# A change to a kernel

A Trainium2 kernel in raw Bass. Each change is traced through the code before it is run; then its result is given, and at the end why.

## The inputs

From the reference program:

~~~python
kernel_name = 'mk_prb_d2_jaxref_r4_fd5a7d'
~~~

The reference program's inputs, by name, type and shape:

~~~text
L0_attn_x: float32 [8, 512, 256]
L0_attn_W_DQ: float32 [128, 16]
L0_attn_W_UQ: float32 [16, 128]
L0_attn_W_DKV: float32 [256, 16]
L0_attn_W_UKV: float32 [32, 256]
L0_attn_W_QR: float32 [64, 16]
L0_attn_W_KR: float32 [64, 16]
L0_attn_W_O: float32 [16, 16]
L0_attn_q_norm_w: float32 [16]
L0_attn_k_norm_w: float32 [16]
L0_ffn_router_weight: float32 [8, 256]
L0_ffn_router_bias: float32 [8]
L0_ffn_gate_up_proj: float32 [8, 1024, 256]
L0_ffn_gate_up_proj_bias: float32 [8, 1024]
L0_ffn_down_proj: float32 [8, 256, 512]
L0_ffn_down_proj_bias: float32 [8, 256]
L1_attn_Wq: float32 [256, 256]
L1_attn_Wk: float32 [256, 256]
L1_attn_Wv: float32 [256, 256]
L1_attn_Wo: float32 [256, 256]
L1_ffn_ln1_w: float32 [256]
L1_ffn_ln2_w: float32 [256]
L1_ffn_Wq: float32 [256, 256]
L1_ffn_Wk: float32 [256, 64]
L1_ffn_Wv: float32 [256, 64]
L1_ffn_Wo: float32 [256, 256]
L1_ffn_Wr: float32 [256, 8]
L1_ffn_Wg: float32 [8, 256, 512]
L1_ffn_Wu: float32 [8, 256, 512]
L1_ffn_Wd: float32 [8, 512, 256]
~~~

## The kernel

This version passes the check below. Parts that the changes do not touch are left out, as marked.

~~~python
from contextlib import ExitStack
import numpy as np
import concourse.bass as bass
from concourse import mybir
P = 128
F32 = mybir.dt.float32
F32R = mybir.dt.float32r
BF16 = mybir.dt.bfloat16
I32 = mybir.dt.int32
ALU = mybir.AluOpType
ACT = mybir.ActivationFunctionType
AX = mybir.AxisListType
RMAX = bass.bass_isa.ReduceOp.max
B, T, D = 8, 512, 256
H, HD = 16, 16
HKV = 4
E, F = 8, 512
NT = T // P
DC = D // P
FC = F // P
NP = H // 2
NTOK = B * T
CHOICES = (4, 2)
TS = 256
XR = D + E
BLOCKS = NTOK // TS + 1
PAD_BLOCKS = 16
ROWS = (E * BLOCKS + PAD_BLOCKS) * TS
GU, DN = DC * 2 * F, FC * D
GB = 2 * GU + 16
TABLE = 80
TILES = tuple(NTOK * k // TS + E - 1 for k in CHOICES)
FIRST_TILE = (0, TILES[0])
PIECES = (15, 6)
SPANS = tuple((a, a - -6 * t // n) for a, t, n in zip((21, 138), TILES, PIECES))
FIRST_GATHERS = 55
# ... lines 37 to 42 stand in the diff
MASKED = -1.0e30
LN_EPS, QK_EPS, RMS_EPS = 1e-5, 1.1920929e-07, 1e-5
# ... lines 45 to 53 left out
PT_AT = {0: 0, 2: 512, 3: 768, 1: 896}
# ... lines 55 to 67 left out
        self.at, self.count, self.former, self.place = {}, {}, {}, {}
# ... lines 69 to 73 left out
        self.at[name], self.count[name], self.place[name] = self.uses, self.by[engine], bank
# ... lines 75 to 82 left out
class Area:
    def __init__(self, nc, at):
        self.nc, self.at = nc, at
    def __call__(self, name, shape, dt=F32):
        size = 2 if dt == BF16 else 4
        for n in shape[1:]:
            size *= n
        made = self.nc.alloc_sbuf_tensor_at(name, shape, dt, offset=self.at)
        self.at += -(-size // 32) * 32
        return made
# ... lines 93 to 100 left out
def build(nc, dram, outs, ctx):
# ... lines 102 to 112 left out
    wu_dram = [nc.dram_tensor(f"wu{i}_scratch", [E, P, GB], F32).ap() for i in range(2)]
    wd_dram = [nc.dram_tensor(f"wd{i}_scratch", [E, P, 2 * DN], F32).ap() for i in range(2)]
# ... lines 115 to 130 left out
    first = sb("first", [P, E])
# ... lines 132 to 140 left out
    V = [sb(f"V{i}", [P, NT, H, HD + 1]) for i in range(2)]
# ... lines 142 to 147 left out
        def new(name):
            s = nc.alloc_semaphore(f"{name}_{nc.next_id()}")
            made.append(s)
            return s
# ... lines 152 to 181 left out
        before = taken[:, 0:32].rearrange("p (t e) -> p t e", e=E)
# ... lines 183 to 230 left out
    def compact_slots(dve, chain, layer, scratch, tabled):
        k = CHOICES[layer]
        own = slots[layer][:, 0:B * NT, :].rearrange("p n k -> p (n k)")
        n, at, beyond, move = (scratch[name] for name in ("n", "at", "beyond", "move"))
# ... lines 235 to 243 left out
        dve.tensor_copy(running[:, :], first[:, :]).then_inc(tabled, 1)
        dve.wait_ge(tabled, 4)
    def pipeline(kinds, its, mems, em=None, boot=None, general=False):
        new, done = sem_maker()
# ... lines 248 to 251 left out
        def loc(n):
            return n - start[kinds[n]]
# ... lines 254 to 259 left out
        plan = {}
# ... lines 261 to 276 left out
        def layer_of(s):
            return int(s >= FIRST_TILE[1])
# ... lines 279 to 310 left out
        if em:
# ... lines 312 to 317 left out
            cleared, tabled, padded = new("cleared"), new("tabled"), new("padded")
            acc_in, extra_in, extra_out, added_one = ([new(f"acc_in{i}") for i in range(4)], new("extra_in"),
# ... lines 320 to 325 stand in the diff
                new("r_comb"), new("r_w"), new("r_slot"), [new(f"scattered{i}") for i in range(4)])
            added = [new(f"added{i}") for i in range(4)]
# ... lines 328 to 334 left out
        tail_units = [(b + i, k) for b in range(0, B, 2) for k in range(CHOICES[1]) for i in range(2)]
        tail_pairs = range(ends_at[1], steps)
        tail_plan = {G: tail_units[len(tail_units) * i // len(tail_pairs):len(tail_units) * (i + 1) // len(tail_pairs)]
                     for i, G in enumerate(tail_pairs)} if em else {}
# ... lines 339 to 344 stand in the diff
                      for i in range(len(FIRST_SCATTERS))} if em else {}
        def routes(G, lag):
            b, odd = divmod(G - lag, 2)
            return em is not None and odd == 0 and 0 <= b < B
        block = nc.Block()
        with block as block:
            @block.tensor
            def _(pe):
# ... lines 353 to 409 left out
                def experts(G, q, some=slice(None)):
                    for what, s, i in plan[G][q][some]:
                        if what == "gate":
                            up(s, i, 0)
                        elif what == "up":
                            up(s, i, 1)
                        else:
                            down(s, i)
                def scores(which, G, units):
# ... lines 419 to 421 left out
                    side = 0 if which == "q" else 1
# ... lines 423 to 428 left out
                    for u in units:
# ... lines 430 to 437 left out
                        for n, (j, blk, first, width) in enumerate(unit):
                            begin = n == 0 and (bare or masks_last)
# ... lines 440 to 457 left out
                def project(n, t):
                    kind = kinds[n]
                    pe.wait_ge(x_act, X.count[f"Tx{n}.1"])
                    tok, w = slice(P * t, P * (t + 1)), mems[kind]["w"]
                    if kind == "mla":
                        for c, part in enumerate("ab"):
                            bank = take(f"proj{n}.{t}{part}", "act")
                            pe.matmul(bank[:, :], xT[:, c, tok], w[:, :, :].rearrange("p m o -> p (m o)"),
# ... lines 466 to 471 stand in the diff
                    for c in range(DC):
                        mm = pe.matmul(bank[:, 0:cols], xT[:, c, tok], w[:, c, 0:cols], start=(c == 0), stop=(c == 1))
                    mm.then_inc(x_full, 1)
                    if kind == "spm":
# ... lines 476 to 495 left out
                def outputs(G):
                    n, p = divmod(G, NP)
                    pt = mems[kinds[n]]["pt"]
                    if G in plan:
                        pe.wait_ge(pt_ready, 4 * (1 + sorted(plan).index(G)))
# ... lines 501 to 685 left out
                def fold():
                    dq, uq, dkv, ukv, kr, qr, wo = (boot["f"][name] for name in ("dq", "uq", "dkv", "ukv", "kr", "qr", "wo"))
# ... lines 688 to 698 left out
                    pe.matmul(ps[:, 48:64], boot["f"]["av"][:, :], wo[:, :], start=True, stop=True).then_inc(products, 1)
# ... lines 700 to 725 left out
            def _(sp):
                def load_rows(n):
                    i = loc(n)
                    if kinds[n] == "gqa":
                        for side in range(2):
                            sp.wait_ge(gathered[side], 32 * CHOICES[0] * (i + 1))
# ... lines 732 to 748 left out
                def load_x(s):
                    own = s - FIRST_TILE[layer_of(s)]
# ... lines 751 to 755 left out
                def load_up(s, m):
                    own = s - FIRST_TILE[layer_of(s)]
                    cols = slice(GU * m, GU if m == 0 else GB)
                    if s >= 2:
                        sp.wait_ge(u_full, 2 * (s - 2) + m + 1)
                        if m == 1:
# ... lines 762 to 767 stand in the diff
                def load_down(s):
                    own = s - FIRST_TILE[layer_of(s)]
# ... lines 770 to 772 left out
                    sp.dma_start(em["dn"][s % 2][:, :].bitcast(F32), wd_dram[layer_of(s)][e]).then_inc(dn_in[s % 2], 16)
                def store_y(s):
                    sp.wait_ge(y_used, 2 * (s + 1))
                    sp.dma_start(ys_blocks[s - FIRST_TILE[layer_of(s)]], em["yb"][s % 2][:, :, :]).then_inc(y_out[s % 2], 16)
                def experts(G, q, some=slice(None)):
                    for what, s, i in plan[G][q][some]:
                        if what == "up" and i == 0 and s == FIRST_TILE[layer_of(s)]:
                            load_x(s + 2)
                        if what == "up" and s + 2 < tiles_to(s):
                            load_up(s + 2, i)
                        if what == "up" and i == 1 and s + 3 < tiles_to(s):
                            load_x(s + 3)
                        if what == "down" and i == 1:
                            if s + 2 < tiles_to(s):
                                load_down(s + 2)
                            store_y(s)
                def load_router():
                    for to, name in ((ro["wr"], "wr0"), (ro["rb"], "rb0"), (ro["db"], "db0")):
                        sp.dma_start(to[tuple(slice(None) for _ in to.shape)], dram[name]).then_inc(router_in, 16)
                    sp.dma_start(ro["extra"][:, :, 0:8], dram["gub"]).then_inc(extra_in, 16)
                    sp.dma_start(ro["extra"][:, :, 8:16], dram["c_hot"]).then_inc(extra_in, 16)
# ... lines 794 to 797 left out
                def store_extra():
                    sp.wait_ge(added_one, 1)
                    for i in range(2):
                        sp.dma_start(wu_dram[i][:, :, 2 * GU:GB].rearrange("e p c -> p e c"),
                                     ro["extra"][:, :, :]).then_inc(extra_out, 16)
                def store_blanks(some):
                    sp.wait_ge(blank, 1)
                    for n in some:
                        sp.dma_start(xs_blocks[E * BLOCKS + n], ro["empty"][:, :, :]).then_inc(blanks_out, 16)
                def load_raw(e):
                    if e:
# ... lines 809 to 814 stand in the diff
                    return frm.bitcast(F32).rearrange("p (m n) -> p m n", m=2)
                def store_raw(e):
                    sp.wait_ge(r_lo, 3 * (e + 1))
                    for part, side in (("hi", 0), ("lo", 1)):
                        frm = ro[part][e % 2]
                        sp.dma_start(halves(wu_dram[0][e], side), by_half(frm[:, 0:GU])).then_inc(r_stored[e % 2], 16)
                        sp.dma_start(wd_dram[0][e][:, DN * side:DN * (side + 1)],
                                     frm[:, GU:GU + DN].bitcast(F32)).then_inc(r_stored[e % 2], 16)
# ... lines 823 to 828 left out
                def load_parts(i):
                    if i:
                        sp.wait_ge(lo_ready, 3 * i)
                    else:
                        for side in range(2):
                            sp.wait_ge(y_out[side], layer_done[0][side])
                    mem = mems["gqa"]
                    sp.dma_start(mem["raw"][:, 0:GU], dram["gu1"][i]).then_inc(raw_in, 16)
                    sp.dma_start(mem["raw"][:, GU:GU + DN], dram["dn1"][i]).then_inc(raw_in, 16)
                def store_parts(i):
                    mem = mems["gqa"]
                    sp.wait_ge(lo_ready, 3 * (i + 1))
                    for part, side in (("hi", 0), ("lo", 1)):
                        sp.dma_start(halves(wu_dram[1][i], side), by_half(mem[part][:, 0:GU])).then_inc(parts_out, 16)
                        sp.dma_start(wd_dram[1][i][:, DN * side:DN * (side + 1)],
                                     mem[part][:, GU:GU + DN].bitcast(F32)).then_inc(parts_out, 16)
                def load_sparse_weights(n):
# ... lines 846 to 848 left out
                    sp.dma_start(mem["w"][:, :, :], dram["w_spm"]).then_inc(w_in, 16)
                    sp.dma_start(mem["keep"][:, :, :], dram["c_keep"]).then_inc(w_in, 16)
                def load_sparse_out(n):
                    sp.wait_ge(x_full, X.full(f"Y{n}.1"))
                    sp.dma_start(mems["spm"]["wo"][:, :, :], dram["wo_spm"]).then_inc(wo_in, 16)
                def clear_ends(layer):
                    sp.wait_ge(cleared, 2 * (layer + 1))
                    for e in range(E):
                        r = sp.value_load(ends[0:1, e:e + 1], min_val=0, max_val=(E * BLOCKS - 1) * TS)
                        sp.dma_start(xs_dram[bass.ds(r, TS), :].rearrange("(t p) d -> p t d", p=P),
                                     ro["empty"][:, :, :]).then_inc(padded, 16)
                    sp.wait_ge(padded, 16 * E * (layer + 1))
                    sp.wait_ge(tabled, 4 * layer + 2)
                def routed():
# ... lines 863 to 869 stand in the diff
                    if b == 0:
                        for side in range(2):
                            sp.wait_ge(y_out[side], layer_done[1][side])
# ... lines 873 to 881 left out
                if boot:
                    for to, frm in boot["weights"]:
                        sp.dma_start(to, frm).then_inc(weights_in, 16)
# ... lines 885 to 892 left out
                if nb > 1:
                    load_rows(1)
# ... lines 895 to 901 stand in the diff
                            store_z(n - 1)
                        load_residual(n)
                    if is_at(n, "gqa"):
# ... lines 905 to 909 left out
                                load_parts(loc(n) + 1)
                        if p == 6 and is_at(n + 2, "spm") and loc(n + 2) == 0:
# ... lines 912 to 920 stand in the diff
                        store_blanks(range(2 * e, 2 * e + 2))
                    if em and G == begins[0] - 2:
# ... lines 923 to 928 stand in the diff
                        if loc(n) == 1 and p == 0:
                            clear_ends(1)
# ... lines 931 to 949 left out
            def _(pool):
                chain = Chain(pool, pool_step)
                def low(g):
                    s, m = g // 2, g % 2
                    pool.wait_ge(ah_ready, g + 1)
                    pool.tensor_tensor(em["al"][s % 2][:, m, :], em["t"][g % 2][:, :],
                                       em["ah"][s % 2][:, m, :].bitcast(F32), ALU.subtract).then_inc(al_ready, 1)
                def experts(G, q, some=slice(None)):
                    for what, s, i in plan[G][q][some]:
                        if what == "up":
                            low(2 * s + i)
                def stack(G):
                    n, p = divmod(G, NP)
                    mem, kind = mems[kinds[n]], kinds[n]
# ... lines 964 to 987 left out
                    if not own_keys:
                        chain.n += 1
                        pool.wait_ge(pool_step, chain.n)
                        pool.tensor_tensor(qs[:, :, :, HD:2 * HD], q, qs[:, :, :, 0:HD], ALU.subtract).then_inc(pool_step, 1)
# ... lines 992 to 999 left out
                    pool.tensor_tensor(qs[:, :, :, HD:2 * HD], q, qs[:, :, :, 0:HD], ALU.subtract).then_inc(pool_step, 1)
                    pool.tensor_tensor(ks[:, :, :, 2 * HD:3 * HD], k, ks[:, :, :, 0:HD], ALU.subtract).then_inc(pool_step, 1)
# ... lines 1002 to 1029 left out
                def first_head_rms(t, heads, ready):
                    own = mems["mla"]["qkn"][:, 2 * H * t:2 * H * (t + 1)].rearrange("p (m h) -> p m h", m=2)[:, :, heads]
                    pool.wait_ge(qk_ms, t + 1)
                    pool.tensor_tensor(own, own, bcast(minus_half[:, 0:1], 1, 2).broadcast_to([P, 2, heads.stop - heads.start]),
                                       ALU.pow).then_inc(ready, 1)
                def gather(b, k, i):
# ... lines 1036 to 1038 left out
                    if b or k:
                        pool.wait_ge(gathered[i], 32 * (CHOICES[0] * b + k))
# ... lines 1041 to 1137 left out
            def _(act):
                late = []
# ... lines 1140 to 1152 left out
                def high(g):
# ... lines 1154 to 1157 left out
                    act.activation(em["ah"][s % 2][:, m, :], em["t"][g % 2][:, :], ACT.Copy).then_inc(ah_ready, 1)
                def take_x(s):
                    act.wait_ge(x_full, X.full(f"Xs{s}"))
                    act.activation(em["xh"][s % 2][:, :], X.bank(f"Xs{s}")[:, :], ACT.Copy).then_inc(xh_ready, 1)
# ... lines 1162 to 1168 left out
                def experts(G, q, some=slice(None)):
                    for what, s, i in plan[G][q][some]:
                        if what == "up":
                            highs()
                            gate(2 * s + i)
                            late.append(2 * s + i)
                            if i == 0 and not last_tile(s):
                                take_x(s + 1)
                        elif what == "down":
                            highs()
                            take_y(s, i)
# ... lines 1180 to 1182 left out
                def take_rows(n):
                    for c in range(DC):
                        name = f"Tx{n}.{c}"
                        act.wait_ge(x_full, X.full(name))
                        if kinds[n] == "gqa":
                            act.activation(xT[:, c, :], X.bank(name)[:, :], ACT.Copy,
                                           scale=mems["gqa"]["ln"][:, c:c + 1]).then_inc(x_act, 1)
                        else:
                            act.activation(xT[:, c, :], X.bank(name)[:, :], ACT.Copy).then_inc(x_act, 1)
                def take_projected(n, t):
                    kind = kinds[n]
                    scale, rows, v_to, ready = 1.0 / 4.0, mems[kind]["qk"][n % 2], V[n % 2], proj_ready[kind]
                    if t == 0 and n >= 2:
                        act.wait_ge(stack_ready, NP * (n - 1))
                    if kind == "mla":
                        for c, part in enumerate("ab"):
# ... lines 1199 to 1201 left out
                            act.activation(rows[:, t, :, P * c:P * (c + 1)],
                                           a[:, 0:3 * P].rearrange("p (m o) -> p m o", m=3), ACT.Copy).then_inc(ready, 1)
                            act.activation(v_to[:, t, 8 * c:8 * (c + 1), 0:HD],
                                           a[:, 3 * P:4 * P].rearrange("p (h o) -> p h o", o=HD), ACT.Copy).then_inc(x_act, 1)
# ... lines 1206 to 1209 left out
                    act.activation(rows[:, t, 0, :], a[:, 0:D], ACT.Copy, scale=scale).then_inc(ready, 1)
                    if kind == "spm":
                        act.activation(rows[:, t, 1, :], a[:, D:2 * D], ACT.Copy).then_inc(x_act, 1)
                        name = f"proj{n}.{t}b"
                        act.wait_ge(x_full, X.full(name))
                        act.activation(v_to[:, t, :, 0:HD], X.bank(name)[:, 0:D].rearrange("p (h o) -> p h o", o=HD),
                                       ACT.Copy).then_inc(x_act, 1)
                    else:
                        act.activation(rows[:, t, 1, 0:64], a[:, D:D + 64], ACT.Copy).then_inc(ready, 1)
                        act.activation(v_to[:, t, 0:HKV, 0:HD], a[:, D + 64:D + 128].rearrange("p (h o) -> p h o", o=HD),
                                       ACT.Copy).then_inc(x_act, 1)
                def take_qk(G):
                    mem = mems[kinds[G // NP]]
                    act.wait_ge(x_full, X.full(f"Tq{G}"))
                    act.activation(mem["qsT"][:, :], X.bank(f"Tq{G}")[:, :], ACT.Copy).then_inc(x_act, 1)
# ... lines 1225 to 1228 left out
                    act.activation(keys[0][0:SW, :], bank[0:SW, :], ACT.Copy).then_inc(k_half, 1)
                    act.activation(keys[1][SW:P, :], bank[SW:P, :], ACT.Copy).then_inc(x_act, 1)
                def probabilities(G, units):
                    kind = kinds[G // NP]
                    if G >= 1:
                        act.wait_ge(x_full, X.full(f"O{G - 1}"))
                    for u in units:
                        unit, bank = K_UNITS[u], S.bank(("k", G, u))
                        act.wait_ge(s_full, S.full(("k", G, u)))
                        j, first = unit[0][0], PT_AT[unit[0][1]]
                        width = sum(w for _, _, _, w in unit)
                        to, frm = mems[kind]["pt"][:, j, first:first + width], bank[:, 0:width]
                        act.activation(to, frm, ACT.Relu if kind == "spm" else ACT.Exp).then_inc(s_act, 1)
                def take_qa(G):
                    act.wait_ge(x_full, X.full(f"Ta{G}"))
                    act.activation(mems[kinds[G // NP]]["qaT"][:, :], X.bank(f"Ta{G}")[:, :], ACT.Copy).then_inc(x_act, 1)
                def take_o(G):
                    act.wait_ge(x_full, X.full(f"O{G}"))
                    act.activation(mems[kinds[G // NP]]["oT"][:, :], X.bank(f"O{G}")[:, :], ACT.Copy).then_inc(x_act, 1)
                def take_turned(name, n):
                    for c in range(DC):
                        act.wait_ge(x_full, X.full(f"{name}{n}.{c}"))
                        act.activation(mems[kinds[n]]["cT"][:, c, :], X.bank(f"{name}{n}.{c}")[:, :], ACT.Copy).then_inc(x_act, 1)
# ... lines 1252 to 1260 left out
                def split_high(n, q):
                    b, mem = loc(n), mems["gqa"]
                    if q == 0:
                        act.wait_ge(raw_in, 32 * (b + 1))
                        if b:
# ... lines 1266 to 1271 stand in the diff
                    if G and G - 1 not in plan:
                        take_o(G - 1)
                    if G in begins:
# ... lines 1275 to 1280 stand in the diff
                    experts(G, 1)
                    if n + 1 < nb and p == 1:
# ... lines 1283 to 1287 left out
                    for q in range(2, 5):
                        experts(G, q)
                    take_o(G)
                    if is_at(n, "mla"):
                        experts(G, 5, slice(0, -1))
# ... lines 1293 to 1301 left out
                def take_routed(b):
                    for c in range(DC):
                        act.wait_ge(x_full, X.full(f"Rx{b}.{c}"))
                        act.activation(ro["turned"][:, c, :], X.bank(f"Rx{b}.{c}")[:, :], ACT.Copy).then_inc(x_act, 1)
                def take_combine(b):
                    act.wait_ge(x_full, X.full(f"Rc{b}"))
                    act.activation(ro["combT"][:, :], X.bank(f"Rc{b}")[0:E, :], ACT.Copy).then_inc(x_act, 1)
# ... lines 1309 to 1311 left out
                def first_high(e):
                    act.wait_ge(r_raw, 32 * (e + 1))
                    if e >= 2:
                        act.wait_ge(r_stored[e % 2], 64 * (e // 2))
                    for q in range(3):
                        sl = slice(third * q, third * (q + 1))
                        act.activation(ro["hi"][e % 2][:, sl], ro["raw"][:, sl], ACT.Copy).then_inc(r_hi, 1)
                def pair_alone(G):
                    n, p = divmod(G, NP)
# ... lines 1321 to 1327 left out
                    if routes(G, 0):
                        take_routed(G // 2)
                    if routes(G, 3):
# ... lines 1331 to 1338 stand in the diff
                        if p == 1:
                            take_turned("Tc", n - 1)
# ... lines 1341 to 1350 left out
                    if G and G - 1 not in plan:
# ... lines 1352 to 1355 left out
                if boot:
                    for to, frm in boot["early"]:
                        act.dma_start(to, frm).then_inc(early_in, 16)
                    for to, frm in boot["consts"]:
                        act.dma_start(to, frm).then_inc(consts_in, 16)
# ... lines 1361 to 1375 left out
            def _(dve):
                chain = Chain(dve, dve_step)
                late = []
# ... lines 1379 to 1387 left out
                def rest(s):
                    dve.wait_ge(xh_ready, s + 1)
                    dve.tensor_tensor(em["xl"][s % 2][:, :], X.bank(f"Xs{s}")[:, :], em["xh"][s % 2][:, :].bitcast(F32),
                                      ALU.subtract).then_inc(x_dve, 1)
# ... lines 1392 to 1430 left out
                def experts(G, q, some=slice(None)):
                    for what, s, i in plan[G][q][some]:
                        if what == "gate":
                            finish()
                            if layer_of(s) == 0:
                                clip_gate(2 * s + i)
                        if what == "up":
                            if layer_of(s) == 0:
                                if i == 0 and not last_tile(s):
                                    rest(s + 1)
                                clip_up(2 * s + i)
                            late.append((s, i))
# ... lines 1443 to 1450 left out
                def row_stats(n):
                    small = stats[n % 2]
                    if kinds[n] == "gqa":
                        for i in range(2):
                            dve.wait_ge(gathered[i], 32 * CHOICES[0] * (loc(n) + 1))
# ... lines 1456 to 1494 left out
                        dve.tensor_scalar(mems["gqa"]["hrow"][:, t, :], acc[:, NT * b + t, :], small[:, 8 + 2 * t:9 + 2 * t],
                                          small[:, 24 + t:25 + t], ALU.subtract, ALU.mult).then_inc(xn_ready, 1)
# ... lines 1497 to 1510 left out
                def head_roots():
                    mem = mems["mla"]
                    x, size = mem["qkn"][:, :], NT * 2 * H
                    y, part = mem["sq"][:, 0:size], mem["sq"][:, size:2 * size]
# ... lines 1515 to 1540 left out
                def rotate(n, t):
                    b, mem = loc(n), mems["gqa"]
                    part, heads = (0, H) if t is not None else (1, HKV)
# ... lines 1544 to 1633 left out
                def heads_out(G):
# ... lines 1635 to 1638 left out
                    to = mem["ctxt"][n % 2][:, :, 2 * HD * p:2 * HD * (p + 1)].rearrange("p t (j d) -> p t j d", j=2)
# ... lines 1640 to 1715 left out
                def split_low(n, q):
# ... lines 1717 to 1719 left out
                    dve.tensor_tensor(mem["lo"][:, sl], mem["raw"][:, sl], mem["hi"][:, sl].bitcast(F32),
                                      ALU.subtract).then_inc(lo_ready, 1)
# ... lines 1722 to 1734 left out
                def route_rows(b):
# ... lines 1736 to 1739 left out
                    for t in range(NT):
                        dve.tensor_scalar(ro["rows"][b % 4][:, t, 0:D], acc[:, NT * b + t, :], small[:, 8 + 2 * t:9 + 2 * t],
                                          small[:, 4 + t:5 + t], ALU.subtract, ALU.mult).then_inc(r_rows, 1)
                def route_select(b):
# ... lines 1744 to 1746 left out
                    dve.tensor_tensor(lg, bank[:, 0:NT * E].rearrange("p (t e) -> p t e", e=E),
                                      bcast(ro["rb"][:, :], 1, NT), ALU.add).then_inc(x_dve, 1)
# ... lines 1749 to 1756 left out
                def route_place(b):
                    dve.wait_ge(x_full, X.full(f"Rk{b}"))
                    take_ranks(dve, X.bank(f"Rk{b}"), ro["big"], (x_dve, X.count[f"Rk{b}"]))
                    place(dve, chain, ro["big"], CHOICES[0], slots[0][:, NT * b:NT * (b + 1), :],
# ... lines 1761 to 1768 left out
                def first_low(e):
                    if e >= 2:
                        dve.wait_ge(r_stored[e % 2], 64 * (e // 2))
                    for q in range(3):
                        sl = slice(third * q, third * (q + 1))
# ... lines 1774 to 1779 stand in the diff
                    tabulate_on(dve, chain, ro["scratch"], ro["empty"], cleared, tabled)
                def first_compact():
                    for i in range(4):
                        dve.wait_ge(scattered[i], per_batch * (B // 4))
                    compact_slots(dve, chain, 0, ro["scratch"], tabled)
                def tile_table():
# ... lines 1786 to 1788 left out
                    tabulate_on(dve, chain, em["scratch"], ro["empty"], cleared, tabled)
                def finals(b):
                    rows = slice(NT * b, NT * (b + 1))
                    dve.wait_ge(added[b % 4], 16 * NT * CHOICES[1] * (b // 4 + 1))
# ... lines 1793 to 1801 left out
                def pair_with_experts(G):
# ... lines 1803 to 1812 left out
                    if is_at(n, "mla") and p == 1 and NP * n - 1 in plan:
                        norm_heads(n, PARTS[2])
                    if G in begins:
                        rest(FIRST_TILE[begins.index(G)])
                        pick_weight(FIRST_TILE[begins.index(G)])
# ... lines 1818 to 1823 stand in the diff
                        head_squares(n + 1, p - 2)
                    experts(G, 2)
                    finish()
                    maxima(G + 1, range(NU // 2))
                    if is_at(n, "mla"):
                        experts(G, 3)
                    maxima(G + 1, range(NU // 2, NU))
                    shift(G + 1)
                    if is_at(n, "spm"):
                        experts(G, 3)
                    for q in range(4, 6):
                        experts(G, q)
# ... lines 1836 to 1840 left out
                def pair_alone(G):
# ... lines 1842 to 1853 left out
                            norm_heads(0, heads)
                    if n + 1 < nb and p == 0 and not grouped_at(n):
# ... lines 1856 to 1862 stand in the diff
                        route_stats((G + 3) // 2)
                    if is_at(n - 1, "gqa") and p == 2:
# ... lines 1865 to 1915 left out
                def fill():
                    for to, amount in boot["fills"]:
                        dve.memset(to, amount).then_inc(filled, 1)
# ... lines 1919 to 1942 left out
                if em:
                    dve.memset(ro["empty"][:, :, :], 0.0).then_inc(blank, 1)
                    dve.wait_ge(extra_in, 32)
                    dve.tensor_scalar(ro["extra"][:, :, 4:8], ro["extra"][:, :, 4:8], 1.0, None, ALU.add).then_inc(added_one, 1)
# ... lines 1947 to 1977 left out
    def load(pairs, fills=()):
        new, done = sem_maker()
        loaded, filled = new("loaded"), new("filled")
        with nc.Block() as block:
            @block.sync
            def _(sp):
                for to, frm in pairs:
                    sp.dma_start(to, frm).then_inc(loaded, 16)
                sp.wait_ge(loaded, 16 * len(pairs))
            @block.vector
            def _(dve):
                for to, value in fills:
                    dve.memset(to, value).then_inc(filled, 1)
# ... lines 1991 to 1993 left out
    at = Area(nc, arena)
# ... lines 1995 to 2012 left out
    two_parts = [Area(nc, qk_at + qk_size * i) for i in range(2)]
    two = [two_parts[i](f"qk{i}", [P, NT, 2, D]) for i in range(2)]
# ... lines 2015 to 2020 stand in the diff
    out_at = at.at
    grouped.update(wo=at("wo_gqa", [P, DC, D]), ln2=at("ln2", [P, D]), wr=at("wr", [P, DC, E]))
    over = Area(nc, weights_at)
    sparse.update(w=over("w_spm", [P, DC, 3 * D]), keep=over("keep", [P, 2, 64]), top=over("top", [P, 5, 8, 8]))
    assert over.at <= out_at
    sparse["wo"] = Area(nc, out_at)("wo_spm", [P, DC, D])
    experts_at = at.at
    pair = range(2)
    em = {"yb": [at(f"yb{i}", [P, 2, D]) for i in pair]}
    scratch_at = at.at
    em.update({
# ... lines 2032 to 2039 left out
        "xh": [at(f"xh{i}", [P, 512], F32R) for i in pair],
        "xl": [at(f"xl{i}", [P, 512], F32R) for i in pair],
# ... lines 2042 to 2048 stand in the diff
    ro.update(wr=over("wr0", [P, DC, E]), rb=over("rb0", [P, E]), extra=over("extra", [P, E, 16]),
              stats=[over(f"stats_r{i}", [P, 64]) for i in pair])
    assert over.at <= scratch_at
    over = Area(nc, scratch_at)
    ro["raw"] = over("raw0", [P, GU + DN])
    ro["scratch"] = table_scratch(Area(nc, scratch_at), 0)
    ro.update(rows=[over(f"rows{i}", [P, NT, XR]) for i in range(4)], turned=over("turned", [P, DC, T]),
# ... lines 2056 to 2061 stand in the diff
    f = {"dq": over("f_dq", [P, P]), "uq": over("f_uq", [P, HD]), "dkv": over("f_dkv", [P, 2, P]),
         "ukv": over("f_ukv", [P, 2, 2 * HD]), "kr": over("f_kr", [64, P]), "qr": over("f_qr", [64, HD]),
         "wo": over("f_wo", [HD, HD]), "av": over("f_av", [HD, P]), "four": over("f_four", [P, 4, HD]),
         "bm": over("f_bm", [P, 8])}
    masks = over("masks", [P, 2, P])
    over = Area(nc, z_at)
    sparse["z"] = [over(f"z{i}", [P, NT, D]) for i in pair]
    over = Area(nc, experts_at)
    grouped.update({
# ... lines 2071 to 2076 left out
        "hi": over("hi", [P, GU + DN], F32R),
        "lo": over("lo", [P, GU + DN], F32R),
    })
    assert over.at <= nc.sbuf_usable_end, over.at
    mems = {"mla": mla, "gqa": grouped, "spm": sparse}
# ... lines 2082 to 2084 left out
    whole = lambda to, name: (to[tuple(slice(None) for _ in to.shape)], dram[name])
    boot = {
        "f": f, "masks": masks, "fills": fills,
        "weights": [whole(f[name], "c_block" if name == "bm" else name)
                    for name in ("dq", "uq", "dkv", "ukv", "kr", "qr", "wo", "bm")],
# ... lines 2090 to 2096 stand in the diff
    found = nc.values_load(flag_int[0:1, 0:1], min_val=0, max_val=1)
    with nc.If(found > 0):
        nc.all_engine_barrier()
        over = Area(nc, experts_at)
        sparse.update(junk=over("junk", [P, 512]), zero=over("zero", [P, 512]))
# ... lines 2102 to 2105 left out
        new, done = sem_maker()
# ... lines 2107 to 2126 left out
def kernel(**inputs):
# ... lines 2128 to 2132 left out
    def experts(w):
        return np.ascontiguousarray(w.reshape(E, -1, P, w.shape[-1]).transpose(0, 2, 1, 3).reshape(E, P, -1))
# ... lines 2135 to 2184 left out
    dram = {k[3:]: nc.dram_tensor(k, list(v.shape), mybir.dt.from_np(v.dtype), kind="ExternalInput").ap()
# ... lines 2186 to 2190 left out
~~~

## The check

Each version is built for the chip and then run in the instruction-level simulator with its race detector on. The run must end, and the outputs must be finite and agree with the reference within bounds. A version can fail by a data race, a semaphore race, a deadlock, NaN or inf, wrong values, a read of memory that it has not written, or a refusal by the build. The simulator fills memory that was never written with NaN and refuses most reads of bytes that still belong to an earlier tile.

## Change 1, to the kernel above

~~~diff
--- before.py
+++ after.py
@@ -37,6 +37,9 @@
 PARTS = (slice(0, 4), slice(4, 10), slice(10, H))
 FIRST_SCATTERS = (10, 5, 5, 10, 10, 8, 10, 5, 5, 5, 5, 10, 12, 12, 12, 4)
 KINDS = ["mla"] * B + ["gqa"] * B + ["spm"] * B
+EARLY = 5
+PIECE = 512
+LATE_AT = 18
 SCATTERS = ((), (), (0,), (1,), (2,), (3, 4), (5,), (6, 7))
 SW = 64
 SHIFT = 3 * HD
@@ -320,6 +323,8 @@
                                                       new("extra_out"), new("added_one"))
             router_in, blank, blanks_out = new("router_in"), new("blank"), new("blanks_out")
             r_raw, r_hi, r_lo, r_stored = new("r_raw"), new("r_hi"), new("r_lo"), [new(f"r_stored{i}") for i in range(2)]
+            l_raw, l_hi, l_lo, l_stored, g_weights = (
+                new("l_raw"), new("l_hi"), new("l_lo"), new("l_stored"), new("g_weights"))
             r_var, r_std, r_rows, r_sel, r_lg, r_exp = (
                 new("r_var"), new("r_std"), new("r_rows"), new("r_sel"), new("r_lg"), new("r_exp"))
             r_comb, r_w, r_slot, scattered = (
@@ -339,6 +344,8 @@
         final_plan = {G + 2: [b for b, k in units if k == 1] for G, units in tail_plan.items()}
         last_finals = [b for G, own in final_plan.items() if G >= steps for b in own]
         third = (GU + DN) // 3
+        late_pieces = [(x, PIECE * i) for x in range(EARLY, E) for i in range((GU + DN) // PIECE)]
+        late_at = {LATE_AT + i: i for i in range(len(late_pieces))} if em else {}
         per_batch = 16 * NT * CHOICES[0]
         scatters = [(b, t, k) for b in range(B) for t in range(NT) for k in range(CHOICES[0])]
         scatter_at = {3 + i: scatters[sum(FIRST_SCATTERS[:i]):sum(FIRST_SCATTERS[:i + 1])]
@@ -466,6 +473,8 @@
                                       start=True, stop=True).then_inc(x_full, 1)
                         return
                     cols = 512 if kind == "spm" else 384
+                    if kind == "gqa" and loc(n) == 0 and t == 0:
+                        pe.wait_ge(g_weights, 16)
                     if kind == "spm" and loc(n) == 0 and t == 0 and not general:
                         pe.wait_ge(w_in, 32)
                     bank = take(f"proj{n}.{t}a", "act")
@@ -762,6 +771,7 @@
                             sp.wait_ge(wsel_ready, s - 1)
                             if layer_of(s - 2) == 0:
                                 sp.wait_ge(u_used, 2 * (s - 1))
+                    rounded(s)
                     e = sp.value_load(table[0:1, 1, own:own + 1], min_val=0, max_val=E - 1)
                     sp.dma_start(em["gu"][s % 2][:, cols].bitcast(F32),
                                  wu_dram[layer_of(s)][e][:, cols]).then_inc(gu_in[m][s % 2], 16)
@@ -809,6 +819,32 @@
                         sp.wait_ge(r_lo, 3 * e)
                     sp.dma_start(ro["raw"][:, 0:GU], dram["gu0"][e]).then_inc(r_raw, 16)
                     sp.dma_start(ro["raw"][:, GU:GU + DN], dram["dn0"][e]).then_inc(r_raw, 16)
+                def load_late(i):
+                    e, at = late_pieces[i]
+                    if i:
+                        sp.wait_ge(l_stored, 32 * i)
+                    frm = dram["gu0"][e][:, at:at + PIECE] if at < GU else dram["dn0"][e][:, at - GU:at - GU + PIECE]
+                    sp.dma_start(ro["late_raw"][:, :].bitcast(F32), frm).then_inc(l_raw, 16)
+                def store_late(i):
+                    e, at = late_pieces[i]
+                    for side, part, ready in ((0, "late_hi", l_hi), (1, "late_raw", l_lo)):
+                        if at < GU:
+                            m, first = divmod(at, GU // 2)
+                            begin = GU * m + GU // 2 * side + first
+                            to = wu_dram[0][e][:, begin:begin + PIECE]
+                        else:
+                            begin = DN * side + at - GU
+                            to = wd_dram[0][e][:, begin:begin + PIECE]
+                        sp.wait_ge(ready, i + 1)
+                        sp.dma_start(to, ro[part][:, :].bitcast(F32)).then_inc(l_stored, 16)
+                def load_group_weights():
+                    sp.wait_ge(l_stored, 32 * len(late_pieces))
+                    sp.dma_start(mems["gqa"]["w"][:, :, :], dram["w_gqa"]).then_inc(g_weights, 16)
+                def rounded(s):
+                    if layer_of(s) == 0 and s % (NTOK // TS) == 0 and s:
+                        e = s // (NTOK // TS) + CHOICES[0]
+                        if e >= EARLY:
+                            sp.wait_ge(l_stored, 32 * ((e - EARLY + 1) * (GU + DN) // PIECE))
                 def halves(to, side):
                     return to[:, 0:2 * GU].rearrange("p (m s n) -> p m s n", m=2, s=2)[:, :, side, :]
                 def by_half(frm):
@@ -863,7 +899,7 @@
                     for i in range(4):
                         sp.wait_ge(scattered[i], per_batch * (B // 4))
                     for i in range(2):
-                        sp.wait_ge(r_stored[i], 64 * (E // 2))
+                        sp.wait_ge(r_stored[i], 64 * len(range(i, EARLY, 2)))
                     sp.wait_ge(extra_out, 32)
                     sp.wait_ge(blanks_out, 16 * PAD_BLOCKS)
                 def load_z(b):
@@ -895,7 +931,17 @@
                 for G in range(steps):
                     n, p = divmod(G, NP)
                     if G in plan:
-                        for q in range(6):
+                        experts(G, 0)
+                        experts(G, 1)
+                        if G in late_at:
+                            store_late(late_at[G])
+                        for q in range(2, 4):
+                            experts(G, q)
+                        if G + 1 in late_at:
+                            load_late(late_at[G + 1])
+                        if G - 4 in late_at and G - 3 not in late_at:
+                            load_group_weights()
+                        for q in range(4, 6):
                             experts(G, q)
                     if is_at(n, "spm") and p == 2:
                         if loc(n):
@@ -912,9 +958,10 @@
                             load_sparse_weights(n + 1)
                     if routes(G, 2):
                         e = (G - 2) // 2
-                        if e + 1 < E:
+                        if e + 1 < EARLY:
                             load_raw(e + 1)
-                        store_raw(e)
+                        if e < EARLY:
+                            store_raw(e)
                         if e < 2:
                             load_acc(4 + 2 * e)
                             load_acc(5 + 2 * e)
@@ -923,6 +970,11 @@
                         clear_ends(0)
                         routed()
                         first_tiles(0)
+                    if G not in plan:
+                        if G in late_at:
+                            store_late(late_at[G])
+                        if G + 1 in late_at:
+                            load_late(late_at[G + 1])
                     if not general and is_at(n, "spm"):
                         if loc(n) == 0 and p == 4:
                             load_sparse_out(n - 1)
@@ -1266,6 +1318,12 @@
                             act.wait_ge(parts_out, 64 * b)
                     sl = slice(third * q, third * (q + 1))
                     act.activation(mem["hi"][:, sl], mem["raw"][:, sl], ACT.Copy).then_inc(hi_ready, 1)
+                def late_high(i):
+                    act.wait_ge(l_raw, 16 * (i + 1))
+                    if i == 0:
+                        for side in range(2):
+                            act.wait_ge(r_stored[side], 64 * len(range(side, EARLY, 2)))
+                    act.activation(ro["late_hi"][:, :], ro["late_raw"][:, :].bitcast(F32), ACT.Copy).then_inc(l_hi, 1)
                 def pair_with_experts(G):
                     n, p = divmod(G, NP)
                     take_qa(G)
@@ -1275,6 +1333,8 @@
                         take_x(FIRST_TILE[begins.index(G)])
                     highs()
                     experts(G, 0)
+                    if G in late_at:
+                        late_high(late_at[G])
                     probabilities(G, range(NU // 2))
                     highs()
                     take_qk(G + 1)
@@ -1331,8 +1391,10 @@
                         take_combine((G - 3) // 2)
                     if routes(G, 2):
                         route_exponents((G - 2) // 2)
-                    if routes(G, 1):
+                    if routes(G, 1) and (G - 1) // 2 < EARLY:
                         first_high((G - 1) // 2)
+                    if G in late_at:
+                        late_high(late_at[G])
                     if is_at(n + 1, "gqa") and 2 <= p <= NT + 1:
                         take_projected(n + 1, p - 2)
                     if is_at(n - 1, "gqa"):
@@ -1774,6 +1836,10 @@
                         dve.wait_ge(r_hi, 3 * e + q + 1)
                         dve.tensor_tensor(ro["lo"][e % 2][:, sl], ro["raw"][:, sl], ro["hi"][e % 2][:, sl].bitcast(F32),
                                           ALU.subtract).then_inc(r_lo, 1)
+                def late_low(i):
+                    dve.wait_ge(l_hi, i + 1)
+                    dve.tensor_tensor(ro["late_raw"][:, :], ro["late_raw"][:, :].bitcast(F32),
+                                      ro["late_hi"][:, :].bitcast(F32), ALU.subtract).then_inc(l_lo, 1)
                 def first_table():
                     dve.wait_ge(r_slot, B)
                     dve.wait_ge(blanks_out, 16 * PAD_BLOCKS)
@@ -1818,6 +1884,8 @@
                     if n + 1 < nb and p == 0:
                         row_stats(n + 1)
                     experts(G, 0)
+                    if G in late_at:
+                        late_low(late_at[G])
                     experts(G, 1)
                     finish()
                     if is_at(n + 1, "mla") and 2 <= p <= 5:
@@ -1856,7 +1924,10 @@
                         normalize(n + 1)
                     if routes(G, 2):
                         route_weigh((G - 2) // 2)
-                        first_low((G - 2) // 2)
+                        if (G - 2) // 2 < EARLY:
+                            first_low((G - 2) // 2)
+                    if G in late_at:
+                        late_low(late_at[G])
                     if routes(G, -1):
                         route_rows((G + 1) // 2)
                     if routes(G, -3) and (G + 3) // 2 >= 2:
@@ -2015,6 +2086,7 @@
     sparse = dict(common, qk=two, cT=two_parts[0]("cT_spm", [P, DC, T]), res=two_parts[1]("res", [P, NT, D]))
     weights_at = at.at
     mla.update(w=at("w_mla", [P, 4, P]), qkn=at("qkn", [P, NT * 2 * H]), qkw=at("qkw", [P, 2, HD]))
+    raw_at = at.at
     grouped = dict(common, qk=two, w=at("w_gqa", [P, DC, 384]), cs=at("cs", [P, NT, 2, HD // 2]), ln=at("ln", [P, 2]))
     sq_at = at.at
     mla["sq"] = grouped["sq"] = at("sq", [P, 512])
@@ -2042,7 +2114,8 @@
     })
     z_at = at.at
     em.update({"gu": [at(f"gu{i}", [P, GB], F32R) for i in pair], "dn": [at(f"dn{i}", [P, 2 * DN], F32R) for i in pair]})
-    assert at.at <= nc.sbuf_usable_end, at.at
+    late = {"late_raw": Area(nc, raw_at)("late_raw", [P, PIECE], F32R), "late_hi": at("late_hi", [P, PIECE], F32R)}
+    assert raw_at + 4 * PIECE <= sq_at and at.at <= nc.sbuf_usable_end, at.at
     over = Area(nc, experts_at)
     ro = {"empty": over("empty", [P, 2, XR])}
     em["scratch"] = table_scratch(Area(nc, scratch_at), 1)
@@ -2056,6 +2129,7 @@
               combT=over("combT", [E, T]), db=over("db0", [E, D]), big=over("big0", [P, 2, NT * E * E]),
               hi=[over(f"hi0{i}", [P, GU + DN], F32R) for i in pair], lo=[over("lo00", [P, GU + DN], F32R)])
     late_at = over.at
+    ro.update(late)
     ro["lo"].append(over("lo01", [P, GU + DN], F32R))
     assert over.at <= nc.sbuf_usable_end, over.at
     over = Area(nc, late_at)
@@ -2090,7 +2164,7 @@
         "early": [whole(ident, "c_ident"), whole(masks, "c_masks"), whole(mla["qkw"], "qkw")],
         "consts": [whole(tie, "c_tie"), whole(upper, "c_upper"), whole(pick, "c_pick"), whole(first, "c_first"),
                    whole(running, "c_first"), whole(steps, "c_steps"), whole(count, "c_count"),
-                   whole(grouped["w"], "w_gqa"), whole(grouped["wo"], "wo_gqa"), whole(grouped["ln"], "ln"),
+                   whole(grouped["wo"], "wo_gqa"), whole(grouped["ln"], "ln"),
                    whole(grouped["ln2"], "ln2"), whole(grouped["wr"], "wr1"), whole(grouped["cs"], "c_rope")],
     }
     pipeline(KINDS, 3 * list(range(B)), mems, em, boot)
~~~

### Trace

**Step 1, the hunks in order.**
- Constants `EARLY = 5`, `PIECE = 512`, `LATE_AT = 18`.
- Five new semaphores: `l_raw`, `l_hi`, `l_lo`, `l_stored`, `g_weights`.
- `late_pieces` and `late_at` place one piece per step G.
- `project` on TensorE waits `g_weights` before the first gqa projection.
- `load_up` calls `rounded(s)` before the table lookup and the `gu` load.
- SP gets `load_late`, `store_late`, `load_group_weights` and `rounded`.
- `routed` waits for fewer `r_stored` increments.
- The SP step loop interleaves late loads and stores with `experts`, and runs them alone outside the plan.
- `load_raw` and `store_raw` are limited to e < 5.
- ScalarE gets `late_high`, VectorE `late_low`, in both kinds of step; `first_high` and `first_low` stop at 5.
- `late_raw` is laid over `w_gqa` at `raw_at`; `late_hi` follows `dn`.
- `w_gqa` leaves the boot list.

**Step 2, the numbers.** DC = 2 and FC = 4, so GU = 2·2·512 = 2048 and DN = 4·256 = 1024; GU + DN = 3072. Each expert has 3072/512 = 6 pieces. Experts 5, 6 and 7 give 18 pieces, so `late_at` maps G = 18 to 0 and G = 35 to 17. NTOK//TS = 4096//256 = 16. TILES = (64 + 7, 32 + 7) = (71, 39), so FIRST_TILE[1] = 71. The first span is 21 to 21 + 29 = 50. Six units a tile and fifteen a step put tile s near G = 21 + 0.4·s.

**Step 3, does the piece chain order its buffer?** Trip 0: `load_late(0)` runs at G = 17, with no wait on `l_stored`, and raises `l_raw` to 16. `late_high(0)` waits for 16 and raises `l_hi` to 1. `late_low(0)` waits `l_hi` at 1, overwrites `late_raw` in place, and raises `l_lo`. `store_late(0)` sends hi after `l_hi` and lo after `l_lo`, and `l_stored` reaches 32. Trip 9 loads only after `sp.wait_ge(l_stored, 32 * i)`, 288, which is every increment of the nine earlier trips. Trip 17 waits 544 and ends at 576. The Trainium skill's DMA page says only the full increment means that data has landed; each wait here is for the full total so far. The reuse of both buffers closes on that line.

**Step 4, are the new operands legal and initialised?** `late_high` reads and writes SBUF on ScalarE; `late_low` reads two SBUF inputs, both at partition 0, so they share a quadrant. The DMA writes all 512 columns of `late_raw` before ScalarE reads them. A 512-column piece lies wholly in one half of m, because GU//2 = 1024 is a multiple of 512; piece at = 1536 gives m = 1, first = 512, and begins 2560 and 3584. Each ends within 2·GU = 4096. The down pieces begin at 0, 512 for hi and 1024, 1536 for lo. All 18 pieces cover the same bytes that `store_raw` covered.

**Step 5, the overlays.** `w_gqa` takes 2·384·4 = 3072 bytes at `raw_at`, after `qk=two`, which was allocated earlier. `late_raw` takes 2048 bytes, so it stays inside `w`, and does not touch `cs`. `load_group_weights` waits 32·18 = 576 and is issued at G = 39, since 35 is in `late_at` and 36 is not. That G is in the plan. The gqa projections start with n = 8, at G = 56 or later, and wait `g_weights` at 16. As for `late_hi`, it can lie over `lo01` and the like; `late_high(0)` waits r_stored at 192 and 128, which are stores 0, 2, 4 and 1, 3. Those are all early stores, and each store waited `r_lo`, so the old users are finished. The added space is 2048 bytes, and the limit is asserted; the total cannot be formed from the printed lines.

**Step 6, the early loops.** `load_raw` now runs to e = 4, and `first_high`, `first_low` and `store_raw` to the same bound. `routed` waits 64·3 and 64·2, matching what those five stores raise. `store_late` at G = 18 to 20 follows the routing block on SP; the ScalarE and VectorE halves run in the same step, and neither waits for a later SP action there.

**Step 7, can `rounded` be met at each tile?** Its test is layer 0, `s % 16 == 0`, s nonzero. The values of s below 71 are 16, 32, 48 and 64.
- s = 16: e = 1 + 4 = 5; it waits 32·6 = 192. The call comes from s = 14, near G = 26, and piece 5 is stored at G = 23.
- s = 32: e = 6; it waits 384. The call is near G = 33, and piece 11 is stored at G = 29.
- s = 48: e = 7; it waits 576. The call is near G = 39, and piece 17 is stored at G = 35.
- s = 64: e = 64//16 + 4 = 8, which passes `if e >= EARLY`. The wait is 32·((8 − 5 + 1)·3072//512) = 32·24 = 768.

**Step 8, can `l_stored` ever reach 768?** Only `store_late` increments it, by 16 twice for each of 18 pieces, so it stops at 576. No line caps e at E − 1. Is tile 64 loaded at all? `layer_of(64)` is `int(64 >= 71)` = 0. `experts` calls `load_up(s + 2, i)` on "up" of s = 62 if `64 < tiles_to(62)`. The body of `tiles_to` is left out, but the layer has 71 tiles by `TILES[0]`, and tiles up to 70 need their weights. The SP queue therefore stops near G = 46, before the `gu` load of tile 64. TensorE then lacks those weights, and the later steps cannot advance. The loop does not clear the semaphore or add another increment.

**Step 9, does the weaker wait at other tiles leave a race?** A token picks four different experts, so expert 5 cannot begin before tile 16, expert 6 before 32, or expert 7 before 48. `load_down` follows `load_up` on the same sequencer, so it inherits the wait. That ordering closes.

**Step 10, weighing.** The one certain fault is the wait for 768 on a semaphore that ends at 576, independent of schedule and data. Nothing earlier in the printed code fails first. The forecast is a hang on SP at `load_up(64, 0)`; the remaining doubt is the unseen `tiles_to`.

Verdict before the run: it deadlocks (chance of passing: 4 in 100).

### Result

The version deadlocked.

~~~text
DeadlockException: Deadlock detected!
simulate(): machine quiescent with 14 timeline(s) still parked — deadlock:
  The program has branches, so an instruction said to be still to come may never run.
  Core 0: SP is stuck at I-30496 (TensorLoad, kernel.py:775): l_stored_270 (Sem199) is 576 and must be >= 768. Everything found on this core that adds to it has run; SP I-28744 (DMACopy, kernel.py:839) is the last in program order.
  Core 0: PE is stuck at I-10001 (EventSemaphore, just before kernel.py:397): gu_in00_232 (Sem161) is 512 and m
~~~

## Trying a fix

Steps 7 and 8 found this fault: SP's stop on l_stored, 576 against 768, is the `rounded(64)` wait with e = 8. PE's gu_in00 at 512 fits the 32 even tiles before 64; its line is cut. Only experts below E need the wait.

~~~diff
--- before.py
+++ after.py
@@ -844,5 +844,5 @@
                     if layer_of(s) == 0 and s % (NTOK // TS) == 0 and s:
                         e = s // (NTOK // TS) + CHOICES[0]
-                        if e >= EARLY:
+                        if EARLY <= e < E:
                             sp.wait_ge(l_stored, 32 * ((e - EARLY + 1) * (GU + DN) // PIECE))
                 def halves(to, side):
~~~

The waits left are 192, 384 and 576, at tiles 16, 32 and 48, all reachable. Tile 64 needs none, because the wait at tile 48 on the same SP queue already covers all 18 pieces. No buffer, count or increment changes. The remaining risk is a fault after tile 64 that the stop hid, such as the gqa weights loaded late; the printed waits order them, so a pass is likely. Chance of passing: 90 in 100.

The patched version passed the check.

The run confirms the cure: tile 64 is loaded without a wait that nothing could satisfy, and no further fault shows up to the end; it was not run on a chip. The bound drops no order and gives up no overlap. Capping the target at the 576 of all 18 pieces would also mend it; that was not run.

## Why change 1 failed

A wait for at least a count can end only if the increments ever issued reach it; here that is the code's own arithmetic. Before the change, `routed` waited 64·(E // 2) on both `r_stored` semaphores, so layer 0's split weights of all eight experts were stored before the first tile load, and no tile load had to wait for those stores by its number. A chip would hang as well (not run): the Trainium skill's page on debugging hangs lists unsatisfiable semaphore waits as a cause.

The trace in hindsight. Step 7 decided it, and step 8 set its target against the supply. Both hold.

Step 8 rested on the left-out body of `tiles_to`; the message settles that doubt, since SP did reach the tile 64 wait. Step 5's remark that `late_hi` "can lie over `lo01`" was a guess at the layout, and step 5 could not form the space total; the build got through to the simulator.

Step 9's ordering claim holds: at most three of a token's four distinct experts exceed 4, so the first five experts fill at least 16 tiles before expert 5 starts. The patched version keeps that ordering.

To carry over. When a change adds a wait whose target is computed from a loop index, evaluate the formula at every index that reaches it, including padding tiles beyond the even split, and compare each target with the total of the increments that can come without that wait ending first.
